# A change to a kernel

A Trainium2 kernel in raw Bass. Each change is traced through the code before it is run; then its result is given, and at the end why.

## The inputs

From the reference program:

~~~python
kernel_name = 'mk_conv_seq_d1_conv_nhwc512_a6ee92'
_drawn_inputs = setup_inputs
def setup_inputs(seed: int = 0):
    np.random.seed(seed)
    _w = jnp.asarray
    def _rec_inputs():
        import jax
        import jax.numpy as jnp
        _gk = jax.random.key(seed)
        x = 7.22e-05 + 1 * jax.random.normal(jax.random.fold_in(_gk, 1), (16, 32, 32, 512), jnp.float32)
        return x
    x = _rec_inputs()
    def _L0_conv_setup():
        import jax, jax.numpy as jnp
        import numpy as np
        N_HEADS = 8
        D_HEAD = 64
        SCALE = D_HEAD ** (-0.5)
        key = jax.random.key(seed)
        k1, k2, k3 = jax.random.split(key, 3)
        B, H, W, C = (16, 32, 32, 512)
        ft = jax.random.normal(k1, (B, H, W, C), dtype=jnp.float32)
        w_qkv = jax.random.normal(k2, (C, N_HEADS * D_HEAD * 3), dtype=jnp.float32) * C ** (-0.5)
        b_qkv = jnp.zeros((N_HEADS * D_HEAD * 3,), dtype=jnp.float32)
        w_out = jax.random.normal(k3, (N_HEADS * D_HEAD, C), dtype=jnp.float32) * (N_HEADS * D_HEAD) ** (-0.5)
        b_out = jnp.zeros((C,), dtype=jnp.float32)
        return {'ft': ft, 'w_qkv': w_qkv, 'b_qkv': b_qkv, 'w_out': w_out, 'b_out': b_out}
    _L0_conv_all = _L0_conv_setup()
    _L0_conv_in = {k: v for k, v in _L0_conv_all.items() if k in ('w_qkv', 'b_qkv', 'w_out', 'b_out', )}
    del _L0_conv_all
    return {
        "x": x,
        "L0_conv_w_qkv": _L0_conv_in["w_qkv"],
        "L0_conv_b_qkv": _L0_conv_in["b_qkv"],
        "L0_conv_w_out": _L0_conv_in["w_out"],
        "L0_conv_b_out": _L0_conv_in["b_out"],
    }
def setup_inputs(seed=0):
    import zlib
    import numpy as np
    out = dict(_drawn_inputs(seed))
    spreads = {'L0_conv_b_qkv': (0.0, 0.1), 'L0_conv_b_out': (0.0, 0.1)}
    factors = {}
    for name, (base, spread) in spreads.items():
        noise = np.random.default_rng([zlib.crc32(name.encode()), seed]).standard_normal(out[name].shape)
        drawn = base * np.exp(spread * noise) if base else spread * noise
        out[name] = jnp.asarray(drawn.astype(out[name].dtype))
    for name, factor in factors.items():
        out[name] = (out[name] * factor).astype(out[name].dtype)
    return out
~~~

## The kernel

This version passes the check below.

~~~python
import math
from contextlib import ExitStack
import concourse.bass as bass
from concourse import mybir
P = 128
BATCH, HEIGHT, WIDTH, CH = 16, 32, 32, 512
TOKENS = HEIGHT * WIDTH
HEADS, DIM = 8, 64
SCALE = DIM ** -0.5
PROB_BIAS = 8 * math.log(2)
QKV = 3 * DIM
TOKEN_TILES = TOKENS // P
CH_TILES = CH // P
HALF = 512
HALVES = TOKENS // HALF
Q_TILES = HALF // P
UNITS = HEADS * HALVES
UNIT = 4
STEPS = UNITS * UNIT
KEYS_PER_STEP = 2
X_SLOTS, Y_SLOTS, O_SLOTS, HI_SLOTS, LO_SLOTS = 2, 3, 3, 4, 2
V_GROUP = HEADS // 2
V_WIDTH = 2 * DIM + 2
PV_W = DIM + 1
SCORE_BANKS, PV_BANK, RING_BANKS, FILL_BANKS = (0, 1, 2), 6, (4, 5), (3, 7)
SCORE_TILES = STEPS * KEYS_PER_STEP
TERMS = 3 * CH_TILES
FIRST_SLOT, LAST_SLOT = -17, STEPS + 12
LOOP_SLOT = 16
X_TRANSPOSE_SLOT = (-17, -17, -16, -15, -14, -13, -12, -11)
O_TRANSPOSE_SLOT = (62, 63, 64, 65, 66, 67, 68, 71)
PROJECT_SLOT = (64, 66, 67, 68, 71, 74, 75, 76)
V_SLOT = ((-14, -13, -12, -9, -6, -5, -4, -1), (15, 18, 19, 20, 23, 26, 27, 28))
Y_BIAS_SLOT = (40, 44, 48, 66, 68, 70, 71, 74)
def qk_parts(h, half):
    begin = 8 * (h - 1)
    if half == 0:
        return [(begin - 3, 0, 4), (begin - 2, 4, TERMS)]
    if h == 1:
        return [(begin + 1, 0, TERMS)]
    return [(begin, 0, 6), (begin + 1, 6, TERMS)]
MAX_TILES = (((0,), (1,)), ((2,), (3,)), ((4, 5), (6,)), ((7,), ()))
def fills_of_slot(c):
    parts = []
    for h in range(HEADS):
        for half in range(HALVES):
            parts += [(("qk", h, half), first, last) for at, first, last in qk_parts(h, half) if at == c]
    for group in range(2):
        parts += [(("v", group, t), 0, TERMS) for t in range(TOKEN_TILES) if V_SLOT[group][t] == c]
    parts += [(("project", t), 0, TERMS) for t in range(TOKEN_TILES) if PROJECT_SLOT[t] == c]
    return parts
def completed_in_slot(c):
    return [w for w, _, last in fills_of_slot(c) if last == TERMS]
def ring_early(c):
    u, at = divmod(c + 5, UNIT)
    return [("row_max", u, n // 2, n % 2) for n in MAX_TILES[at][0]] if 0 <= u < UNITS else []
def ring_late(c):
    u, at = divmod(c + 5, UNIT)
    if not 0 <= u < UNITS:
        return []
    return [("row_max", u, n // 2, n % 2) for n in MAX_TILES[at][1]] + ([("shift", u)] if at == 3 else [])
def transposes_of_slot(c):
    return ([("x_transpose", t) for t in range(TOKEN_TILES) if X_TRANSPOSE_SLOT[t] == c]
            + [("o_transpose", t) for t in range(TOKEN_TILES) if O_TRANSPOSE_SLOT[t] == c])
CANONICAL = range(FIRST_SLOT, LAST_SLOT + 1)
def rank(w):
    kind = w[0]
    if kind == "row_max":
        return (w[1] * Q_TILES + w[2]) * HALVES + w[3]
    if kind == "qk":
        return w[1] * HALVES + w[2]
    if kind == "v":
        return w[1] * TOKEN_TILES + w[2]
    return w[1]
PER_BATCH = {"row_max": UNITS * Q_TILES * HALVES, "shift": UNITS, "qk": HEADS * HALVES, "v": 2 * TOKEN_TILES,
             "x_transpose": TOKEN_TILES, "o_transpose": TOKEN_TILES, "project": TOKEN_TILES}
def in_order(of_slot):
    begun = []
    for b in range(BATCH):
        for c in CANONICAL:
            begun += [((STEPS * b + c, phase, b, n), b, w) for phase, work in enumerate(of_slot(c)) for n, w in enumerate(work)]
    return [(b, w) for _, b, w in sorted(begun)]
RING_ORDER = in_order(lambda c: (ring_early(c), ring_late(c)))
FILL_ORDER = in_order(lambda c: ([w for w, first, _ in fills_of_slot(c) if first == 0], transposes_of_slot(c)))
FILL_PIECES = in_order(lambda c: (fills_of_slot(c), [(w, 0, TERMS) for w in transposes_of_slot(c)]))
def banks_in_turn():
    steady = [w for b, w in RING_ORDER if b == 5]
    first = RING_ORDER.index((5, steady[0]))
    banks = {w: RING_BANKS[(RING_ORDER.index((5, w)) - first) % len(RING_BANKS)] for w in steady}
    full, of = dict.fromkeys(FILL_BANKS, -1), {}
    for n, (b, (w, first, last)) in enumerate(FILL_PIECES):
        if first == 0:
            of[b, w] = min(FILL_BANKS, key=lambda k: full[k])
        full[of[b, w]] = n if last == TERMS else len(FILL_PIECES)
        assert 3 >= b or b >= BATCH - 1 or last < TERMS or of[b, w] == of[b - 1, w], (b, w)
    return {**banks, **{w: k for (b, w), k in of.items() if b == 5}}
BANK_OF = banks_in_turn()
def before_in_bank():
    found, latest = {}, {}
    for order in (RING_ORDER, FILL_ORDER):
        for b, w in order:
            bank = BANK_OF[w]
            if bank in latest:
                found[b, w] = (latest[bank][0] - b, latest[bank][1])
            latest[bank] = (b, w)
    return found
BEFORE_IN_BANK = before_in_bank()
def score_bank(n):
    return SCORE_BANKS[n % len(SCORE_BANKS)]
def tiles_since(n):
    return next(d for d in range(1, SCORE_TILES) if score_bank((n - d) % SCORE_TILES) == score_bank(n))
POOL_STEPS = (0, 1, 2, 4, 5, 6)
def on_pool(s):
    return s % 8 in POOL_STEPS
def low_parts(g):
    whole, rest = divmod(g + 1, 8)
    return whole * sum(on_pool(t) == on_pool(g) for t in range(8)) + sum(on_pool(t) == on_pool(g) for t in range(rest))
LOW_PARTS = {who: STEPS // 8 * sum(on_pool(t) == who for t in range(8)) for who in (False, True)}
def wait_for(engine, semaphore, i, per_batch, n):
    if isinstance(i, int):
        if i * per_batch + n > 0:
            engine.wait_ge(semaphore, i * per_batch + n)
    else:
        assert n > 0, n
        engine.wait_ge(semaphore, i * per_batch + n)
def slots(batches):
    return {"first": [(c, (0,)) for c in range(FIRST_SLOT, LOOP_SLOT)],
            "loop": [(c, (0, 1)) for c in range(LOOP_SLOT, LOOP_SLOT + STEPS)],
            "last": [(c, (0,)) for c in range(LOOP_SLOT, LAST_SLOT + 2)]}[batches]
def step_of(g, rels):
    return divmod(g, STEPS) if g // STEPS in rels else None
def attention_block(nc: bass.Bass, x, w_qkv, b_qkv, w_out, b_out, out):
    f32, f32r, f16 = mybir.dt.float32, mybir.dt.float32r, mybir.dt.float16
    ALU, ACT, AX = mybir.AluOpType, mybir.ActivationFunctionType, mybir.AxisListType
    x_tok = x.rearrange("b h w c -> b (h w) c")
    out_tok = out.rearrange("b h w c -> b (h w) c")
    with ExitStack() as ctx:
        def sb(name, shape, dt):
            return ctx.enter_context(nc.sbuf_tensor(name, shape, dt))
        def sem(name):
            return ctx.enter_context(nc.semaphore(name))
        wqkv_hi = sb("wqkv_hi", [P, CH_TILES, HEADS * QKV], f32r)
        wqkv_lo = sb("wqkv_lo", [P, CH_TILES, HEADS * QKV], f32r)
        wout_hi = sb("wout_hi", [P, CH_TILES, CH], f32r)
        wout_lo = sb("wout_lo", [P, CH_TILES, CH], f32r)
        xT_hi = sb("xT_hi", [P, CH_TILES, TOKENS], f32r)
        xT_lo = sb("xT_lo", [P, CH_TILES, TOKENS], f32r)
        oT_hi = sb("oT_hi", [P, O_SLOTS, CH_TILES, P], f32r)
        oT_lo = sb("oT_lo", [P, O_SLOTS, CH_TILES, P], f32r)
        x_in = sb("x_in", [P, X_SLOTS, CH], f32)
        o_heads = sb("o_heads", [P, TOKEN_TILES, CH], f32)
        v_parts = sb("v_parts", [P, TOKEN_TILES, HEADS, V_WIDTH], f16)
        k_lo_hi = sb("k_lo_hi", [P, 2, TOKENS], f32r)
        k_shift = sb("k_shift", [P, 2, TOKENS], f32r)
        q_hi_hi = sb("q_hi_hi", [P, 2, TOKENS], f32r)
        q_shift = sb("q_shift", [P, 2, TOKENS], f32r)
        p_full = sb("p_full", [P, 2, KEYS_PER_STEP, HALF], f32)
        p_hi = sb("p_hi", [P, HI_SLOTS, KEYS_PER_STEP, HALF], f16)
        p_lo = sb("p_lo", [P, LO_SLOTS, KEYS_PER_STEP, HALF], f16)
        y_tile = sb("y_tile", [P, Y_SLOTS, CH], f32)
        identity = sb("identity", [P, P], f32)
        qk_bias = sb("qk_bias", [P, HEADS], f32)
        v_bias = sb("v_bias", [P, CH_TILES], f32)
        out_bias = sb("out_bias", [P, CH], f32)
        minus_block = sb("minus_block", [Q_TILES, Q_TILES, P], f32)
        max_parts = sb("max_parts", [P, 2, Q_TILES, 2], f32)
        row_max = sb("row_max", [P, 2, Q_TILES], f32)
        prob_bias = sb("prob_bias", [P, 1], f32)
        inv_sum = sb("inv_sum", [P, Q_TILES], f32)
        stage = o_heads
        zeros = p_full[:, 0, 0, 0:P]
        bias_hi, bias_lo = k_lo_hi[:, 0, 0:CH], k_lo_hi[:, 1, 0:CH]
        psum = ctx.enter_context(nc.psum_tensor("psum", [P, 8, HALF], f32))
        pv = psum[:, PV_BANK, 0:Q_TILES * PV_W].rearrange("p (t e) -> p t e", e=PV_W)
        def bank(w):
            return psum[:, BANK_OF[w], :]
        def scores(s, n):
            return psum[:, score_bank(KEYS_PER_STEP * s + n), :]
        weights_in = sem("weights_in")
        consts_in = sem("consts_in")
        w_hi_done = sem("w_hi_done")
        w_lo_done = sem("w_lo_done")
        bias_product = sem("bias_product")
        bias_ready = sem("bias_ready")
        consts_ready = sem("consts_ready")
        fixed_ready = sem("fixed_ready")
        x_loaded = [sem(f"x_loaded{k}") for k in range(X_SLOTS)]
        y_loaded = [sem(f"y_loaded{t}") for t in range(TOKEN_TILES)]
        y_stored = [sem(f"y_stored{t}") for t in range(TOKEN_TILES)]
        y_biased = sem("y_biased")
        ready = {kind: sem(f"{kind}_ready") for kind in PER_BATCH}
        hi_done = {kind: sem(f"{kind}_hi_done") for kind in ("qk", "v", "x_transpose", "o_transpose")}
        done = {kind: sem(f"{kind}_done") for kind in PER_BATCH}
        max_joined = sem("max_joined")
        k_shift_ready = [sem(f"k_shift_ready{k}") for k in range(HALVES)]
        q_hi_hi_ready = [sem(f"q_hi_hi_ready{k}") for k in range(HALVES)]
        scores_ready = sem("scores_ready")
        exp_done = sem("exp_done")
        p_lo_ready = [sem(f"p_lo_ready{k}") for k in range(2)]
        DVE, POOL = False, True
        pv_done = sem("pv_done")
        inv_ready = sem("inv_ready")
        o_ready = sem("o_ready")
        zeroed = sem("zeroed")
        block = ctx.enter_context(nc.Block())
        def key_tile(step, n):
            return KEYS_PER_STEP * (step % UNIT) + n
        def wait_work(engine, signal, i, r, w):
            wait_for(engine, signal[w[0]], i, PER_BATCH[w[0]], r * PER_BATCH[w[0]] + rank(w) + 1)
        def wait_low(engine, i, g):
            wait_for(engine, p_lo_ready[on_pool(g)], i, LOW_PARTS[on_pool(g)], low_parts(g))
        @block.sync
        def _(sp):
            w_view = w_qkv.rearrange("(c p) n -> p c n", p=P)
            wo_view = w_out.rearrange("(c p) n -> p c n", p=P)
            for c in range(CH_TILES):
                for n in range(2):
                    sp.dma_start(stage[:, 2 * c + n, :], w_view[:, c, n * HALF:(n + 1) * HALF]).then_inc(weights_in, 16)
            with nc.allow_non_contiguous_dma(reason="biases, once"):
                sp.dma_start(qk_bias[:, :], b_qkv.rearrange("(h e) -> e h", e=QKV)[0:P, :]).then_inc(consts_in, 16)
                for parity in range(2):
                    sp.dma_start(v_bias[parity * DIM:(parity + 1) * DIM, :],
                                 b_qkv.rearrange("(c h e) -> h e c", h=2, e=QKV)[parity, 2 * DIM:QKV, :]).then_inc(consts_in, 16)
            sp.dma_start(out_bias[:, :], b_out.rearrange("(o n) -> o n", o=1).broadcast_to([P, CH])).then_inc(consts_in, 16)
            def x_load(b, t):
                if b > 0 or t >= X_SLOTS:
                    wait_for(sp, ready["x_transpose"], b, TOKEN_TILES, t - X_SLOTS + 1)
                sp.dma_start(x_in[:, t % X_SLOTS, :], x_tok[b, t * P:(t + 1) * P, :]).then_inc(x_loaded[t % X_SLOTS], 16)
            def copy_hi(b, h, half):
                cols = slice(half * HALF, (half + 1) * HALF)
                wait_for(sp, hi_done["qk"], b, PER_BATCH["qk"], rank(("qk", h, half)) + 1)
                sp.dma_start(q_hi_hi[DIM:P, h % 2, cols].bitcast(f32),
                             q_hi_hi[0:DIM, h % 2, cols].bitcast(f32)).then_inc(q_hi_hi_ready[half], 16)
                sp.dma_start(k_shift[DIM:P, h % 2, cols].bitcast(f32),
                             k_lo_hi[DIM:P, h % 2, cols].bitcast(f32)).then_inc(k_shift_ready[half], 16)
            def y_load(b, t):
                if t >= Y_SLOTS:
                    wait_for(sp, y_stored[t - Y_SLOTS], b, 16, 16)
                else:
                    last = max(u for u in range(TOKEN_TILES) if u % Y_SLOTS == t)
                    wait_for(sp, y_stored[last], b, 16, 0)
                sp.dma_start(y_tile[:, t % Y_SLOTS, :], x_tok[b, t * P:(t + 1) * P, :]).then_inc(y_loaded[t], 16)
            def y_store(b, t):
                wait_for(sp, done["project"], b, TOKEN_TILES, t + 1)
                sp.dma_start(out_tok[b, t * P:(t + 1) * P, :], y_tile[:, t % Y_SLOTS, :]).then_inc(y_stored[t], 16)
            for t in range(X_SLOTS):
                x_load(0, t)
            sp.wait_ge(w_lo_done, 8)
            for c in range(CH_TILES):
                sp.dma_start(stage[:, c, :], w_view[:, c, 2 * HALF:3 * HALF]).then_inc(weights_in, 16)
                sp.dma_start(stage[:, 4 + c, :], wo_view[:, c, :]).then_inc(weights_in, 16)
            for g in range(FIRST_SLOT, STEPS * (BATCH - 1) + LAST_SLOT + 2):
                for b in range(BATCH):
                    c = g - STEPS * b
                    if not FIRST_SLOT <= c <= LAST_SLOT + 1:
                        continue
                    for w in completed_in_slot(c):
                        if w[0] == "qk":
                            copy_hi(b, w[1], w[2])
                    for t in range(TOKEN_TILES):
                        if PROJECT_SLOT[t] == c:
                            y_store(b, t)
                            if t + Y_SLOTS < TOKEN_TILES:
                                y_load(b, t + Y_SLOTS)
                        if X_TRANSPOSE_SLOT[t] == c:
                            if t + X_SLOTS < TOKEN_TILES:
                                x_load(b, t + X_SLOTS)
                            elif b + 1 < BATCH:
                                x_load(b + 1, t + X_SLOTS - TOKEN_TILES)
                        if t < Y_SLOTS and Y_BIAS_SLOT[t] - 4 == c:
                            y_load(b, t)
            for t in range(TOKEN_TILES):
                sp.wait_ge(y_stored[t], 16 * BATCH)
        @block.gpsimd
        def _(pool):
            nc.gpsimd.memset(identity[:, :], 0.0).then_inc(consts_ready, 1)
            nc.gpsimd.memset(minus_block[:, :, :], 0.0).then_inc(consts_ready, 1)
            pool.wait_ge(consts_ready, 2)
            nc.gpsimd.affine_select(out=identity[:, :], in_=identity[:, :], compare_op=ALU.not_equal, fill=1.0,
                                    base=0, pattern=[[-1, P]], channel_multiplier=1).then_inc(consts_ready, 1)
            nc.gpsimd.affine_select(out=minus_block[:, :, :], in_=minus_block[:, :, :], compare_op=ALU.not_equal,
                                    fill=-1.0, base=0, pattern=[[-1, Q_TILES], [0, P]],
                                    channel_multiplier=1).then_inc(consts_ready, 1)
            pool.wait_ge(bias_ready, 1)
            def step_lo(i, g):
                wait_for(pool, exp_done, i, SCORE_TILES, KEYS_PER_STEP * (g + 1))
                wait_for(pool, pv_done, i, STEPS, g + 1 - LO_SLOTS)
                nc.gpsimd.tensor_tensor(p_lo[:, g % LO_SLOTS, :, :], p_full[:, g % 2, :, :],
                                        p_hi[:, g % HI_SLOTS, :, :], ALU.subtract).then_inc(p_lo_ready[POOL], 1)
            def y_bias(i, r, t):
                wait_for(pool, y_loaded[t], i, 16, 16 * (r + 1))
                nc.gpsimd.tensor_tensor(y_tile[:, t % Y_SLOTS, :], y_tile[:, t % Y_SLOTS, :], out_bias[:, :],
                                        ALU.add).then_inc(y_biased, 1)
            def run(i, part):
                for g, rels in slots(part):
                    if step_of(g, rels) is not None and on_pool(g):
                        step_lo(i, g)
                    for r in rels:
                        for t in range(TOKEN_TILES):
                            if Y_BIAS_SLOT[t] == g - STEPS * r:
                                y_bias(i, r, t)
            run(0, "first")
            with pool.Fori(0, BATCH - 1) as i:
                run(i, "loop")
            run(BATCH - 1, "last")
        @block.tensor
        def _(pe):
            pe.wait_ge(consts_ready, 4)
            pe.wait_ge(w_lo_done, 2 * TOKEN_TILES + CH_TILES)
            pe.wait_ge(fixed_ready, 1)
            for c in range(CH_TILES):
                cols = slice(c * P, (c + 1) * P)
                nc.tensor.matmul(psum[:, FILL_BANKS[0], :], bias_hi[:, cols], wout_hi[:, c, :], start=c == 0, stop=False)
                nc.tensor.matmul(psum[:, FILL_BANKS[0], :], bias_hi[:, cols], wout_lo[:, c, :], start=False, stop=False)
                last = nc.tensor.matmul(psum[:, FILL_BANKS[0], :], bias_lo[:, cols], wout_hi[:, c, :], start=False,
                                        stop=c == CH_TILES - 1)
            last.then_inc(bias_product, 1)
            pe.wait_ge(bias_ready, 1)
            def claim(i, r, w):
                if isinstance(i, int):
                    if (i + r, w) in BEFORE_IN_BANK:
                        d, before = BEFORE_IN_BANK[i + r, w]
                        wait_work(pe, done, i, r + d, before)
                else:
                    for b in range(BATCH - 1):
                        assert BEFORE_IN_BANK[b + r, w] == BEFORE_IN_BANK[r + 5, w], (b, r, w, BEFORE_IN_BANK[b + r, w])
                    d, before = BEFORE_IN_BANK[r + 5, w]
                    wait_work(pe, done, i, r + d, before)
            def three_terms(a_hi, a_lo, b_hi, b_lo):
                return [pair for c in range(CH_TILES) for pair in
                        ((a_hi(c), b_hi(c)), (a_hi(c), b_lo(c)), (a_lo(c), b_hi(c)))]
            def terms_of(w):
                if w[0] == "qk":
                    toks = slice(w[2] * HALF, (w[2] + 1) * HALF)
                    cols = slice(w[1] * QKV, w[1] * QKV + 2 * DIM)
                    return three_terms(lambda c: wqkv_hi[:, c, cols], lambda c: wqkv_lo[:, c, cols],
                                       lambda c: xT_hi[:, c, toks], lambda c: xT_lo[:, c, toks])
                if w[0] == "v":
                    toks = slice(w[2] * P, (w[2] + 1) * P)
                    heads = slice(w[1] * V_GROUP, (w[1] + 1) * V_GROUP)
                    def v_cols(weights):
                        return lambda c: weights[:, c, :].rearrange("p (h e) -> p h e", e=QKV)[:, heads, 2 * DIM:QKV]
                    return three_terms(lambda c: xT_hi[:, c, toks], lambda c: xT_lo[:, c, toks],
                                       v_cols(wqkv_hi), v_cols(wqkv_lo))
                slot = w[1] % O_SLOTS
                return three_terms(lambda c: oT_hi[:, slot, c, :], lambda c: oT_lo[:, slot, c, :],
                                   lambda c: wout_hi[:, c, :], lambda c: wout_lo[:, c, :])
            def fill(i, r, w, first, last):
                if first == 0:
                    claim(i, r, w)
                    source = {"qk": ("x_transpose", 4 * w[-1] + 3), "v": ("x_transpose", w[-1]),
                              "project": ("o_transpose", w[-1])}[w[0]]
                    wait_work(pe, done, i, r, source)
                width = V_GROUP * DIM if w[0] == "v" else HALF
                for n, (a, b) in list(enumerate(terms_of(w)))[first:last]:
                    matmul = nc.tensor.matmul(bank(w)[:, 0:width], a, b, start=n == 0, stop=n == TERMS - 1)
                if last == TERMS:
                    matmul.then_inc(ready[w[0]], 1)
            def transpose(i, r, w):
                claim(i, r, w)
                t = w[1]
                if w[0] == "x_transpose":
                    wait_for(pe, x_loaded[t % X_SLOTS], i, TOKEN_TILES // X_SLOTS * 16,
                             16 * (TOKEN_TILES // X_SLOTS * r + t // X_SLOTS + 1))
                    src = x_in[:, t % X_SLOTS, :]
                else:
                    wait_for(pe, o_ready, i, UNITS, UNITS * r + UNITS - 1 + t // Q_TILES)
                    src = o_heads[:, t, :]
                for c in range(CH_TILES):
                    last = nc.tensor.transpose(bank(w)[:, c * P:(c + 1) * P], src[:, c * P:(c + 1) * P], identity[:, :])
                last.then_inc(ready[w[0]], 1)
            def row_max_tile(i, r, w):
                _, u, q_tile, k_half = w
                h, half = divmod(u, HALVES)
                claim(i, r, w)
                wait_work(pe, done, i, r, ("qk", h, 1))
                wait_for(pe, q_hi_hi_ready[half], i, HEADS * 16, (HEADS * r + h + 1) * 16)
                q0 = half * HALF + q_tile * P
                nc.tensor.matmul(bank(w), q_hi_hi[:, h % 2, q0:q0 + P],
                                 k_lo_hi[:, h % 2, k_half * HALF:(k_half + 1) * HALF],
                                 start=True, stop=True).then_inc(ready["row_max"], 1)
            def shift_tile(i, r, w):
                u = w[1]
                claim(i, r, w)
                wait_for(pe, max_joined, i, UNITS, UNITS * r + u + 1)
                nc.tensor.transpose(bank(w)[0:Q_TILES, 0:P], row_max[:, u % 2, :],
                                    identity[:, :]).then_inc(ready["shift"], 1)
            def ring(i, r, w):
                if w[0] == "row_max":
                    row_max_tile(i, r, w)
                else:
                    shift_tile(i, r, w)
            def step_scores(i, g):
                r, s = divmod(g, STEPS)
                u = s // UNIT
                h, half = divmod(u, HALVES)
                if s % UNIT == 0:
                    wait_work(pe, done, i, r, ("shift", u))
                    if half == 0:
                        for k in range(HALVES):
                            wait_for(pe, k_shift_ready[k], i, HEADS * 16, (HEADS * r + h + 1) * 16)
                cols = slice(half * HALF, (half + 1) * HALF)
                for n in range(KEYS_PER_STEP):
                    tile = KEYS_PER_STEP * s + n
                    wait_for(pe, exp_done, i, SCORE_TILES, SCORE_TILES * r + tile + 1 - tiles_since(tile))
                    keys = slice(key_tile(s, n) * P, (key_tile(s, n) + 1) * P)
                    nc.tensor.matmul(scores(s, n), k_lo_hi[:, h % 2, keys], q_hi_hi[:, h % 2, cols],
                                     start=True, stop=False)
                    nc.tensor.matmul(scores(s, n), k_shift[:, h % 2, keys], q_shift[:, h % 2, cols],
                                     start=False, stop=True).then_inc(scores_ready, 1)
            def step_pv(i, g):
                r, s = divmod(g, STEPS)
                u = s // UNIT
                h = u // HALVES
                if s % (V_GROUP * HALVES * UNIT) == 0:
                    wait_work(pe, done, i, r, ("v", h // V_GROUP, TOKEN_TILES - 1))
                if s % UNIT == 0:
                    wait_for(pe, o_ready, i, UNITS, UNITS * r + u)
                wait_for(pe, exp_done, i, SCORE_TILES, KEYS_PER_STEP * (g + 1))
                wait_low(pe, i, g)
                for n in range(KEYS_PER_STEP):
                    kt = key_tile(s, n)
                    for qt in range(Q_TILES):
                        qs = slice(qt * P, (qt + 1) * P)
                        hi, lo = p_hi[:, s % HI_SLOTS, n, qs], p_lo[:, s % LO_SLOTS, n, qs]
                        nc.tensor.matmul(pv[:, qt, :], hi, v_parts[:, kt, h, DIM:DIM + PV_W],
                                         start=kt == 0 and qt == 0, stop=False, skip_group_check=True)
                        nc.tensor.matmul(pv[:, qt, 0:DIM], hi, v_parts[:, kt, h, 0:DIM],
                                         start=False, stop=False, skip_group_check=True)
                        last = nc.tensor.matmul(pv[:, qt, :], lo, v_parts[:, kt, h, DIM:DIM + PV_W],
                                                start=False, stop=kt == TOKEN_TILES - 1, skip_group_check=True)
                last.then_inc(pv_done, 1)
            def run(i, part):
                for g, rels in slots(part):
                    for r in rels:
                        for w in ring_early(g - STEPS * r):
                            ring(i, r, w)
                    for r in rels:
                        for piece in fills_of_slot(g - STEPS * r):
                            fill(i, r, *piece)
                    if step_of(g + 1, rels) is not None:
                        step_scores(i, g + 1)
                    for r in rels:
                        for w in ring_late(g - STEPS * r):
                            ring(i, r, w)
                    for r in rels:
                        for w in transposes_of_slot(g - STEPS * r):
                            transpose(i, r, w)
                    if step_of(g - 1, rels) is not None:
                        step_pv(i, g - 1)
            run(0, "first")
            with pe.Fori(0, BATCH - 1) as i:
                run(i, "loop")
            run(BATCH - 1, "last")
        @block.scalar
        def _(act):
            for n in range(2 * TOKEN_TILES):
                rnd, slot = divmod(n, 8)
                if slot == 0:
                    act.wait_ge(weights_in, 128 * (rnd + 1))
                if rnd == 0:
                    c, part = divmod(slot, 2)
                    dst = wqkv_hi[:, c, part * HALF:(part + 1) * HALF]
                elif slot < CH_TILES:
                    dst = wqkv_hi[:, slot, 2 * HALF:3 * HALF]
                else:
                    dst = wout_hi[:, slot - CH_TILES, :]
                nc.scalar.copy(dst, stage[:, slot, :]).then_inc(w_hi_done, 1)
            act.wait_ge(consts_in, 64)
            act.wait_ge(fixed_ready, 1)
            for c in range(CH_TILES):
                nc.scalar.activation(bias_hi[:, c * P:(c + 1) * P], zeros, ACT.Identity, bias=v_bias[:, c:c + 1]).then_inc(w_hi_done, 1)
            def transposed_hi(i, r, w):
                t = w[1]
                wait_work(act, ready, i, r, w)
                dst = xT_hi[:, :, t * P:(t + 1) * P] if w[0] == "x_transpose" else oT_hi[:, t % O_SLOTS, :, :]
                nc.scalar.copy(dst, bank(w).rearrange("p (c k) -> p c k", c=CH_TILES)).then_inc(hi_done[w[0]], 1)
            def qk_hi(i, r, w):
                _, h, half = w
                cols = slice(half * HALF, (half + 1) * HALF)
                wait_work(act, ready, i, r, w)
                wait_for(act, scores_ready, i, SCORE_TILES, SCORE_TILES * r + 8 * KEYS_PER_STEP * (h - 1))
                nc.scalar.activation(q_hi_hi[0:DIM, h % 2, cols], bank(w)[0:DIM, :], ACT.Identity,
                                     bias=qk_bias[0:DIM, h:h + 1])
                nc.scalar.activation(k_lo_hi[DIM:P, h % 2, cols], bank(w)[DIM:P, :], ACT.Identity,
                                     bias=qk_bias[DIM:P, h:h + 1]).then_inc(hi_done["qk"], 1)
            def v_hi(i, r, w):
                _, group, t = w
                wait_work(act, ready, i, r, w)
                heads = slice(group * V_GROUP, (group + 1) * V_GROUP)
                nc.scalar.copy(v_parts[:, t, heads, DIM:2 * DIM],
                               bank(w)[:, 0:V_GROUP * DIM].rearrange("p (h d) -> p h d", d=DIM)).then_inc(hi_done["v"], 1)
            def exp_step(i, g):
                s = g % STEPS
                if g >= 2 or not isinstance(i, int):
                    wait_low(act, i, g - 2)
                wait_for(act, pv_done, i, STEPS, g + 1 - HI_SLOTS)
                for n in range(KEYS_PER_STEP):
                    wait_for(act, scores_ready, i, SCORE_TILES, KEYS_PER_STEP * g + n + 1)
                    nc.scalar.activation(p_full[:, s % 2, n, :], scores(s, n), ACT.Exp, scale=SCALE, bias=prob_bias[:, :])
                    nc.scalar.activation(p_hi[:, s % HI_SLOTS, n, :], scores(s, n), ACT.Exp,
                                         scale=SCALE, bias=prob_bias[:, :]).then_inc(exp_done, 1)
            def run(i, part):
                for g, rels in slots(part):
                    if step_of(g, rels) is not None:
                        exp_step(i, g)
                    for r in rels:
                        for w in completed_in_slot(g - STEPS * r):
                            if w[0] == "qk":
                                qk_hi(i, r, w)
                            elif w[0] == "v":
                                v_hi(i, r, w)
                    for r in rels:
                        for w in transposes_of_slot(g - STEPS * r):
                            transposed_hi(i, r, w)
            run(0, "first")
            with act.Fori(0, BATCH - 1) as i:
                run(i, "loop")
            run(BATCH - 1, "last")
        @block.vector
        def _(dve):
            nc.vector.memset(k_shift[0:DIM, :, :].bitcast(f32), 0.0).then_inc(zeroed, 1)
            nc.vector.memset(q_shift[0:DIM, :, :].bitcast(f32), 0.0)
            nc.vector.memset(v_parts[:, :, :, 2 * DIM:V_WIDTH], 1.0)
            nc.vector.memset(zeros, 0.0)
            nc.vector.memset(prob_bias[:, :], PROB_BIAS)
            dve.wait_ge(zeroed, 1)
            nc.vector.memset(k_shift[0:Q_TILES, :, :].bitcast(f32), 1.0).then_inc(fixed_ready, 1)
            for n in range(2 * TOKEN_TILES):
                rnd, slot = divmod(n, 8)
                dve.wait_ge(w_hi_done, n + 1)
                if rnd == 0:
                    c, part = divmod(slot, 2)
                    where = (slice(None), c, slice(part * HALF, (part + 1) * HALF))
                    hi, lo = wqkv_hi[where], wqkv_lo[where]
                elif slot < CH_TILES:
                    where = (slice(None), slot, slice(2 * HALF, 3 * HALF))
                    hi, lo = wqkv_hi[where], wqkv_lo[where]
                else:
                    hi, lo = wout_hi[:, slot - CH_TILES, :], wout_lo[:, slot - CH_TILES, :]
                nc.vector.tensor_tensor(lo, stage[:, slot, :], hi.bitcast(f32), ALU.subtract).then_inc(w_lo_done, 1)
            dve.wait_ge(consts_in, 64)
            for c in range(CH_TILES):
                dve.wait_ge(w_hi_done, 2 * TOKEN_TILES + c + 1)
                cols = slice(c * P, (c + 1) * P)
                nc.vector.tensor_scalar(bias_lo[:, cols], bias_hi[:, cols].bitcast(f32), v_bias[:, c:c + 1], -1.0,
                                        ALU.subtract, ALU.mult).then_inc(w_lo_done, 1)
            dve.wait_ge(bias_product, 1)
            nc.vector.tensor_tensor(out_bias[:, :], psum[:, FILL_BANKS[0], :], out_bias[:, :], ALU.add).then_inc(bias_ready, 1)
            dve.wait_ge(consts_ready, 4)
            def transposed_lo(i, r, w):
                t = w[1]
                wait_work(dve, hi_done, i, r, w)
                toks = slice(t * P, (t + 1) * P)
                hi, lo = ((xT_hi[:, :, toks], xT_lo[:, :, toks]) if w[0] == "x_transpose"
                          else (oT_hi[:, t % O_SLOTS, :, :], oT_lo[:, t % O_SLOTS, :, :]))
                nc.vector.tensor_tensor(lo, bank(w).rearrange("p (c k) -> p c k", c=CH_TILES),
                                        hi.bitcast(f32), ALU.subtract).then_inc(done[w[0]], 1)
            def v_lo(i, r, w):
                _, group, t = w
                wait_work(dve, hi_done, i, r, w)
                heads = slice(group * V_GROUP, (group + 1) * V_GROUP)
                nc.vector.tensor_tensor(v_parts[:, t, heads, 0:DIM],
                                        bank(w)[:, 0:V_GROUP * DIM].rearrange("p (h d) -> p h d", d=DIM),
                                        v_parts[:, t, heads, DIM:2 * DIM], ALU.subtract).then_inc(done["v"], 1)
            def qk_lo(i, r, w):
                _, h, half = w
                src = bank(w)
                wait_work(dve, hi_done, i, r, w)
                cols = slice(half * HALF, (half + 1) * HALF)
                nc.vector.scalar_tensor_tensor(k_lo_hi[0:DIM, h % 2, cols], src[DIM:P, :], qk_bias[DIM:P, h:h + 1],
                                               k_lo_hi[DIM:P, h % 2, cols].bitcast(f32), ALU.add, ALU.subtract)
                nc.vector.scalar_tensor_tensor(q_shift[DIM:P, h % 2, cols], src[0:DIM, :], qk_bias[0:DIM, h:h + 1],
                                               q_hi_hi[0:DIM, h % 2, cols].bitcast(f32), ALU.add,
                                               ALU.subtract).then_inc(done["qk"], 1)
            def project_add(i, r, w):
                t = w[1]
                wait_for(dve, y_biased, i, TOKEN_TILES, TOKEN_TILES * r + t + 1)
                wait_work(dve, ready, i, r, w)
                y = y_tile[:, t % Y_SLOTS, :]
                nc.vector.tensor_tensor(y, bank(w), y, ALU.add).then_inc(done["project"], 1)
            def row_max_part(i, r, w):
                _, u, q_tile, k_half = w
                wait_work(dve, ready, i, r, w)
                nc.vector.reduce_max(max_parts[:, u % 2, q_tile, k_half:k_half + 1], bank(w),
                                     AX.X).then_inc(done["row_max"], 1)
                if (q_tile, k_half) == (Q_TILES - 1, 1):
                    wait_work(dve, done, i, r, w)
                    nc.vector.tensor_reduce(row_max[:, u % 2, :], max_parts[:, u % 2, :, :], AX.X,
                                            ALU.max).then_inc(max_joined, 1)
            def shift_rows(i, r, w):
                h, half = divmod(w[1], HALVES)
                wait_work(dve, ready, i, r, w)
                nc.vector.tensor_tensor(
                    q_shift[0:Q_TILES, h % 2, half * HALF:(half + 1) * HALF].rearrange("r (t q) -> r t q", q=P),
                    bank(w)[0:Q_TILES, 0:P].rearrange("r (o q) -> r o q", o=1).broadcast_to([Q_TILES, Q_TILES, P]),
                    minus_block[:, :, :], ALU.mult).then_inc(done["shift"], 1)
            def step_lo(i, g):
                s = g % STEPS
                wait_for(dve, exp_done, i, SCORE_TILES, KEYS_PER_STEP * (g + 1))
                wait_for(dve, pv_done, i, STEPS, g + 1 - LO_SLOTS)
                nc.vector.tensor_tensor(p_lo[:, s % LO_SLOTS, :, :], p_full[:, s % 2, :, :],
                                        p_hi[:, s % HI_SLOTS, :, :], ALU.subtract).then_inc(p_lo_ready[DVE], 1)
            def unit_output(i, g):
                r, s = divmod(g, STEPS)
                u = s // UNIT
                h, half = divmod(u, HALVES)
                wait_for(dve, pv_done, i, STEPS, g + 1)
                wait_for(dve, o_ready, i, UNITS, UNITS * r + u)
                if h == 0:
                    wait_for(dve, ready["o_transpose"], i, TOKEN_TILES, TOKEN_TILES * (r - 1) + Q_TILES * (half + 1))
                nc.vector.reciprocal(inv_sum[:, :].rearrange("p (t o) -> p t o", o=1),
                                     pv[:, :, DIM:PV_W]).then_inc(inv_ready, 1)
                wait_for(dve, inv_ready, i, UNITS, UNITS * r + u + 1)
                nc.vector.tensor_tensor(
                    o_heads[:, half * Q_TILES:(half + 1) * Q_TILES, h * DIM:(h + 1) * DIM], pv[:, :, 0:DIM],
                    inv_sum[:, :].rearrange("p (t o) -> p t o", o=1).broadcast_to([P, Q_TILES, DIM]),
                    ALU.mult).then_inc(o_ready, 1)
            def run(i, part):
                for g, rels in slots(part):
                    for r in rels:
                        for w in ring_early(g - STEPS * r):
                            row_max_part(i, r, w)
                    if step_of(g - 2, rels) is not None and (g - 2) % UNIT == UNIT - 1:
                        unit_output(i, g - 2)
                    if step_of(g, rels) is not None and not on_pool(g):
                        step_lo(i, g)
                    for r in rels:
                        for w in ring_late(g - STEPS * r):
                            if w[0] == "row_max":
                                row_max_part(i, r, w)
                            else:
                                shift_rows(i, r, w)
                    for r in rels:
                        for w in completed_in_slot(g - STEPS * r):
                            if w[0] == "qk":
                                qk_lo(i, r, w)
                            elif w[0] == "v":
                                v_lo(i, r, w)
                            else:
                                project_add(i, r, w)
                    for r in rels:
                        for w in transposes_of_slot(g - STEPS * r):
                            transposed_lo(i, r, w)
            run(0, "first")
            with dve.Fori(0, BATCH - 1) as i:
                run(i, "loop")
            run(BATCH - 1, "last")
_INPUTS = ["x", "L0_conv_w_qkv", "L0_conv_b_qkv", "L0_conv_w_out", "L0_conv_b_out"]
def kernel(**inputs):
    import numpy as np
    import concourse.bacc as bacc
    from concourse.bass_utils import run_bass_kernel_spmd
    nc = bacc.Bacc("TRN2", target_bir_lowering=False, num_devices=1)
    arrays, args = {}, []
    for name in _INPUTS:
        a = np.ascontiguousarray(inputs[name])
        arrays[f"in_{name}"] = a
        args.append(nc.dram_tensor(f"in_{name}", a.shape, mybir.dt.from_np(a.dtype), kind="ExternalInput").ap())
    result = nc.dram_tensor("result", (BATCH, HEIGHT, WIDTH, CH), mybir.dt.float32, kind="ExternalOutput").ap()
    attention_block(nc, *args, result)
    done = run_bass_kernel_spmd(nc, [arrays], core_ids=[0])
    return done.results[0]["result"]
~~~

## The check

Each version is built for the chip and then run in the instruction-level simulator with its race detector on. The run must end, and the outputs must be finite and agree with the reference within bounds. A version can fail by a data race, a semaphore race, a deadlock, NaN or inf, wrong values, a read of memory that it has not written, or a refusal by the build. The simulator fills memory that was never written with NaN and refuses most reads of bytes that still belong to an earlier tile. The race detector takes semaphore waits and drains, with what follows from them, as order. Queue order serves between TensorE's matmuls and transposes, except in the row-tile case below; on another engine it does not order a compute instruction's write after an earlier compute instruction's read, whatever the distance. It also counts as data races, when nothing orders them, two engines on one PSUM bank and 32-partition quadrant, reads included; two matmuls from different row tiles of one tiling mode into one bank and quadrant; and two Pool instructions in which different Q7 cores both read or both write the same 16 partitions, the cores being counted from each operand's start partition. A wait on an engine's compute instruction covers its earlier compute instructions. Most reads of SBUF or PSUM bytes last written under another tensor's name are refused, padding included.

## Change 1, to the kernel above

~~~diff
--- before.py
+++ after.py
@@ -25,13 +25,14 @@
 SCORE_BANKS, PV_BANK, RING_BANKS, FILL_BANKS = (0, 1, 2), 6, (4, 5), (3, 7)
 SCORE_TILES = STEPS * KEYS_PER_STEP
 TERMS = 3 * CH_TILES
-FIRST_SLOT, LAST_SLOT = -17, STEPS + 12
-LOOP_SLOT = 16
+FIRST_SLOT, LAST_SLOT = -17, STEPS + 39
+LOOP_SLOT = 46
 X_TRANSPOSE_SLOT = (-17, -17, -16, -15, -14, -13, -12, -11)
-O_TRANSPOSE_SLOT = (62, 63, 64, 65, 66, 67, 68, 71)
-PROJECT_SLOT = (64, 66, 67, 68, 71, 74, 75, 76)
-V_SLOT = ((-14, -13, -12, -9, -6, -5, -4, -1), (15, 18, 19, 20, 23, 26, 27, 28))
-Y_BIAS_SLOT = (40, 44, 48, 66, 68, 70, 71, 74)
+O_TRANSPOSE_SLOT = (62, 63, 64, 65, 67, 68, 69, 72)
+PROJECT_PARTS = (((64, 0, TERMS),), ((66, 0, TERMS),), ((67, 0, TERMS),), ((68, 0, TERMS),), ((71, 0, TERMS),),
+                 ((74, 0, 6), (76, 6, TERMS)), ((98, 0, 6), (99, 6, TERMS)), ((100, 0, 6), (103, 6, TERMS)))
+V_SLOT = ((-14, -13, -12, -9, -6, -5, -4, -1), (11, 15, 18, 20, 23, 26, 28, 31))
+Y_BIAS_SLOT = (54, 56, 58, 66, 69, 71, 73, 76)
 def qk_parts(h, half):
     begin = 8 * (h - 1)
     if half == 0:
@@ -47,10 +48,12 @@
             parts += [(("qk", h, half), first, last) for at, first, last in qk_parts(h, half) if at == c]
     for group in range(2):
         parts += [(("v", group, t), 0, TERMS) for t in range(TOKEN_TILES) if V_SLOT[group][t] == c]
-    parts += [(("project", t), 0, TERMS) for t in range(TOKEN_TILES) if PROJECT_SLOT[t] == c]
+    parts += [(("project", t), first, last) for t in range(TOKEN_TILES) for at, first, last in PROJECT_PARTS[t] if at == c]
     return parts
 def completed_in_slot(c):
     return [w for w, _, last in fills_of_slot(c) if last == TERMS]
+def at_end(c):
+    return c % 8 in (2, 7)
 def ring_early(c):
     u, at = divmod(c + 5, UNIT)
     return [("row_max", u, n // 2, n % 2) for n in MAX_TILES[at][0]] if 0 <= u < UNITS else []
@@ -81,8 +84,9 @@
             begun += [((STEPS * b + c, phase, b, n), b, w) for phase, work in enumerate(of_slot(c)) for n, w in enumerate(work)]
     return [(b, w) for _, b, w in sorted(begun)]
 RING_ORDER = in_order(lambda c: (ring_early(c), ring_late(c)))
-FILL_ORDER = in_order(lambda c: ([w for w, first, _ in fills_of_slot(c) if first == 0], transposes_of_slot(c)))
-FILL_PIECES = in_order(lambda c: (fills_of_slot(c), [(w, 0, TERMS) for w in transposes_of_slot(c)]))
+FILL_PIECES = in_order(lambda c: ([] if at_end(c) else fills_of_slot(c), [(w, 0, TERMS) for w in transposes_of_slot(c)],
+                                  fills_of_slot(c) if at_end(c) else []))
+FILL_ORDER = [(b, w) for b, (w, first, _) in FILL_PIECES if first == 0]
 def banks_in_turn():
     steady = [w for b, w in RING_ORDER if b == 5]
     first = RING_ORDER.index((5, steady[0]))
@@ -90,7 +94,7 @@
     full, of = dict.fromkeys(FILL_BANKS, -1), {}
     for n, (b, (w, first, last)) in enumerate(FILL_PIECES):
         if first == 0:
-            of[b, w] = min(FILL_BANKS, key=lambda k: full[k])
+            of[b, w] = FILL_BANKS[0] if w == ("project", 6) else min(FILL_BANKS, key=lambda k: full[k])
         full[of[b, w]] = n if last == TERMS else len(FILL_PIECES)
         assert 3 >= b or b >= BATCH - 1 or last < TERMS or of[b, w] == of[b - 1, w], (b, w)
     return {**banks, **{w: k for (b, w), k in of.items() if b == 5}}
@@ -258,7 +262,7 @@
                         if w[0] == "qk":
                             copy_hi(b, w[1], w[2])
                     for t in range(TOKEN_TILES):
-                        if PROJECT_SLOT[t] == c:
+                        if ("project", t) in completed_in_slot(c):
                             y_store(b, t)
                             if t + Y_SLOTS < TOKEN_TILES:
                                 y_load(b, t + Y_SLOTS)
@@ -435,9 +439,10 @@
                     for r in rels:
                         for w in ring_early(g - STEPS * r):
                             ring(i, r, w)
-                    for r in rels:
-                        for piece in fills_of_slot(g - STEPS * r):
-                            fill(i, r, *piece)
+                    if not at_end(g):
+                        for r in rels:
+                            for piece in fills_of_slot(g - STEPS * r):
+                                fill(i, r, *piece)
                     if step_of(g + 1, rels) is not None:
                         step_scores(i, g + 1)
                     for r in rels:
@@ -448,6 +453,10 @@
                             transpose(i, r, w)
                     if step_of(g - 1, rels) is not None:
                         step_pv(i, g - 1)
+                    if at_end(g):
+                        for r in rels:
+                            for piece in fills_of_slot(g - STEPS * r):
+                                fill(i, r, *piece)
             run(0, "first")
             with pe.Fori(0, BATCH - 1) as i:
                 run(i, "loop")
@@ -490,6 +499,13 @@
                 heads = slice(group * V_GROUP, (group + 1) * V_GROUP)
                 nc.scalar.copy(v_parts[:, t, heads, DIM:2 * DIM],
                                bank(w)[:, 0:V_GROUP * DIM].rearrange("p (h d) -> p h d", d=DIM)).then_inc(hi_done["v"], 1)
+            def fills_hi(i, g, rels):
+                for r in rels:
+                    for w in completed_in_slot(g - STEPS * r):
+                        if w[0] == "qk":
+                            qk_hi(i, r, w)
+                        elif w[0] == "v":
+                            v_hi(i, r, w)
             def exp_step(i, g):
                 s = g % STEPS
                 if g >= 2 or not isinstance(i, int):
@@ -504,15 +520,13 @@
                 for g, rels in slots(part):
                     if step_of(g, rels) is not None:
                         exp_step(i, g)
-                    for r in rels:
-                        for w in completed_in_slot(g - STEPS * r):
-                            if w[0] == "qk":
-                                qk_hi(i, r, w)
-                            elif w[0] == "v":
-                                v_hi(i, r, w)
+                    if not at_end(g):
+                        fills_hi(i, g, rels)
                     for r in rels:
                         for w in transposes_of_slot(g - STEPS * r):
                             transposed_hi(i, r, w)
+                    if at_end(g):
+                        fills_hi(i, g, rels)
             run(0, "first")
             with act.Fori(0, BATCH - 1) as i:
                 run(i, "loop")
@@ -601,6 +615,15 @@
                 wait_for(dve, pv_done, i, STEPS, g + 1 - LO_SLOTS)
                 nc.vector.tensor_tensor(p_lo[:, s % LO_SLOTS, :, :], p_full[:, s % 2, :, :],
                                         p_hi[:, s % HI_SLOTS, :, :], ALU.subtract).then_inc(p_lo_ready[DVE], 1)
+            def fills_lo(i, g, rels):
+                for r in rels:
+                    for w in completed_in_slot(g - STEPS * r):
+                        if w[0] == "qk":
+                            qk_lo(i, r, w)
+                        elif w[0] == "v":
+                            v_lo(i, r, w)
+                        else:
+                            project_add(i, r, w)
             def unit_output(i, g):
                 r, s = divmod(g, STEPS)
                 u = s // UNIT
@@ -631,17 +654,13 @@
                                 row_max_part(i, r, w)
                             else:
                                 shift_rows(i, r, w)
-                    for r in rels:
-                        for w in completed_in_slot(g - STEPS * r):
-                            if w[0] == "qk":
-                                qk_lo(i, r, w)
-                            elif w[0] == "v":
-                                v_lo(i, r, w)
-                            else:
-                                project_add(i, r, w)
+                    if not at_end(g):
+                        fills_lo(i, g, rels)
                     for r in rels:
                         for w in transposes_of_slot(g - STEPS * r):
                             transposed_lo(i, r, w)
+                    if at_end(g):
+                        fills_lo(i, g, rels)
             run(0, "first")
             with dve.Fori(0, BATCH - 1) as i:
                 run(i, "loop")
~~~

### Trace

1. The diff, in order.
- Constants: `LAST_SLOT` becomes 103 and `LOOP_SLOT` 46. O transposes 4 to 7 move to 67, 68, 69, 72. `PROJECT_PARTS` splits projects 5, 6, 7. V group 1 and `Y_BIAS_SLOT` move.
- `fills_of_slot` takes project pieces; `at_end(c)` is new.
- `FILL_PIECES` gains a third phase, and `FILL_ORDER` is derived from it.
- `("project", 6)` is forced into bank 3.
- SP stores y when a project completes.
- PE, ACT and DVE run fills last in slots 2 and 7 mod 8.

2. Slot coverage. "first" runs -17..45, the loop runs 46..109 with r = 0, 1, and "last" runs 46..104. With r=1 the loop sees c = -18..45, so batch b gets -17..45 from trip b-1 and 46..109 from trip b. Project 7 ends at 103, inside both. Scores run one step ahead (first to 46, loop from 47) and PV one behind (first to 44, loop from 45): no step is lost or doubled. `qk(7,0)` has pieces at 45 and 46, crossing the boundary in a fixed bank with fixed term numbers 0..3 and 4..11. SP's range ends at 64*15+105, which also covers 104.

3. Do the PE, ACT and DVE orders match the Python order? 64 is a multiple of 8, so `at_end(g)` equals `at_end(g - STEPS * r)`. PE issues fills then transposes normally, and transposes then fills in an end slot; phases 0/1/2 of `FILL_PIECES` say the same, with older batches first. ACT and DVE put `fills_hi` and `fills_lo` on the matching side of the transposes. Slot 50: x transpose 4, then v(0,0), on all three. Slot 63: o transpose 1, then v(0,7), on all three. The helpers are defined after the functions they call.

4. Can three fills be open over two banks? Project 5 is open 10..12 in next-batch numbering, with v(1,0) at 11. Project 7 is open 36..39, with `qk(6,0)` at 37..38. Project 6 occupies 34..35, after `qk(5,1)` closed at 33. Slot 53 has `qk(0,0)` and x transpose 7; slot 69 = 5 has `qk(2,0)` and o transpose 6; slot 72 = 8 has `qk(2,1)` and o transpose 7. At most two are ever open, so the minimum picks a closed bank, and the forced bank 3 at 34 is closed too. The Trainium skill's PSUM page says a starting matmul clears bits over its whole bank; open groups sit in different banks, so the split accumulations survive.

5. Do the bank assertions hold? From slot 34 of any batch ≥ 1: project 6 bank 3, project 7 bank 7, `qk(6,0)` bank 3, `qk(6,1)` bank 3 (38 is older than 39), `qk(7,0)` bank 7, x transpose 0 bank 3, x transpose 1 bank 7. The state is reset each batch, so it is periodic from batch 2; the assertion starts at b=4. Batch 0 lacks earlier projects, but using the batch-5 map on a subset of the same intervals adds no overlap.

6. Does `claim` in the loop agree for b=0? At c ≥ 46, x transpose 0 follows `qk(6,1)` and x transpose 1 follows `qk(7,0)`, both in batch 0, as in batch 5. `qk(7,0)` is claimed at 45, so with r=1: its predecessor is project 7 with d=-1, count 0*8+8 = 8 > 0. `qk(7,1)` at 48 follows x transpose 0 of the next batch, d=+1, which exists up to batch 15. Other register waits: `qk_hi` at r=0 meets only h=7, n=96; `unit_output` with h=0 occurs at g=69 and 73, r=1, n=4 and 8. All are positive.

7. Is an oT slot rewritten while a project still reads it? Slots are t%3. O transpose 3 (65) follows project 0 (64). Transpose 4 (67) follows project 1, at the end of 66. Transpose 5 (68) follows project 2 (67), 6 (69) follows 3 (68), and 7 (72) follows 4, at the end of 71. In the next batch transposes 0, 1, 2 at 126, 127, 128 follow projects 6, 7, 5 at 99, 103, 76. ACT's `wait_work(act, ready, i, r, w)` waits for a later PE instruction, and the skill's TensorE page says matmuls complete in program order. DVE's earlier read of the hi part is covered because the project waited on `done` of that transpose. No overlap is left.

8. O heads. Transposes 4..7 come after `unit_output(63)` at slot 65. The next batch's unit 1 output at 73 waits for eight `o_transpose` ready counts; transpose 7 is on PE at 72, before the PV work that depends on that output. Neither a race nor a cycle follows.

9. V group 1. First write at slot 11; the previous batch's last PV is at slot 1, and ACT waits on a later PE ready. Last write at the end of 31; PV(32) at slot 33 waits for `("v", 1, 7)`. The xT columns are overwritten only from 47. Counts rise with t, so rank matches increment order. Group 0's final tile at the end of -1 precedes PV(0) at slot 1.

10. The y ring, three slots. Loads 0..2 at 50, 52, 54 wait for stores 6, 7, 5 of the previous batch, made at slots 35, 39, 12. Bias 3 at 66 needs store 0 (64); bias 4 at 69 needs project 1 (66 end); bias 5 at 71 needs project 2 (67); bias 6 at 73 needs project 3 (68); bias 7 at 76 needs project 4 (71 end). Projects need their own bias: 3 at 68 after 66, 4 at 71 after 69, 5 at 76 after 71. Could Pool block what PE needs? Pool at 69 waits on PE slot 66 and DVE slot 66, which need Pool steps no later than 65. Each wait points backwards. `completed_in_slot` places each store and the dependent load at the finishing slot, and `y_store` waits for `done["project"]`, so split projects are not stored halfway.

11. SP blocking. At 66 it waits for project 1, placed after PE's PV(65). Row-max work at 67 needs copies issued at 62 and 65. The copy for `qk(2,1)` at 73 follows store 4 at 71, which needs DVE slot 71 only. No later SP operation feeds these waits.

12. ACT in an end slot with a v fill waits for it before `exp_step(g+1)`. PE had already issued scores(g+1) and PV(g-1), which need exp(g) and exp(g-1) at most. This also closes. PSUM reads stay ordered by ready, `hi_done`, `done`, and the next claim.

13. Weighing: no fault found. The riskiest new access is o transpose 4 writing oT slot 1 just after project 1's late fill at 66; PE order plus the `ready["o_transpose"]` wait closes it. Next is the forced bank, closed by its claim and the periodic map. The forecast is a pass.

Verdict before the run: it passes the check (chance of passing: 89 in 100).

### Result

The version passed the check.

## Why change 1 passed

A near version failed with a data race:

~~~text
RaceCondition: Single-core race (core 0)
READ(oT_hi) without proper synchronization with prior op WRITE(oT_hi) which is Activation instruction #373, but this READ is only synchronized with Activation instructions through #370.
Prior Instruction I-10206 : ACT TensorCopy wait:S[o_transpose_ready]>=R[Activation_tmp_10203] out=[dt.float32r@oT_hi_set+512:[[1536, 128], [1, 512]]] in=[dt.float32@psum_set+1536:[[4096, 128], [1, 512]]]  update:S[o_transpose_hi_done]++1
[cut]
~~~

From that version to this one:

~~~diff
--- before.py
+++ after.py
@@ -29,5 +29,5 @@
 LOOP_SLOT = 46
 X_TRANSPOSE_SLOT = (-17, -17, -16, -15, -14, -13, -12, -11)
-O_TRANSPOSE_SLOT = (62, 63, 64, 65, 66, 67, 68, 71)
+O_TRANSPOSE_SLOT = (62, 63, 64, 65, 67, 68, 69, 72)
 PROJECT_PARTS = (((64, 0, TERMS),), ((66, 0, TERMS),), ((67, 0, TERMS),), ((68, 0, TERMS),), ((71, 0, TERMS),),
                  ((74, 0, 6), (76, 6, TERMS)), ((98, 0, 6), (99, 6, TERMS)), ((100, 0, 6), (103, 6, TERMS)))
~~~

The place closest to breaking is oT slot 1, shared by token tiles 1, 4 and 7 (`t % O_SLOTS`). Project 1 reads it in slot 66, and 66 % 8 = 2 makes that an `at_end` slot, so PE issues the project after the slot's transposes.

The line that keeps this right is `O_TRANSPOSE_SLOT = (62, 63, 64, 65, 67, 68, 69, 72)`. PE then issues o transpose 4 after project 1. ACT writes the slot only after `ready["o_transpose"]` for transpose 4, and the Trainium skill's TensorE page says matmuls complete in program order, so the earlier read is covered.

The near version had transpose 4 at 66. There PE issues it first, and ACT may overwrite slot 1 before project 1 reads it: project 1 waits on `done` of o transpose 1 and on its bank's claim, and nothing holds ACT back until that read.

The message fits. Its write is at `oT_hi_set+512`, and a slot holds 4 * 128 = 512 elements, so this is slot 1; `psum_set+1536` is bank 3. The reader is not named; likely it is project 1. PE's scores wait in that slot reaches the first exp tile of step 66, which likely is #370, while #373 is likely the hi copy for transpose 4.

By the code, transpose 7 at 71 against project 4 (also an end slot) had the same fault (not run).

The rule comes from the code's order and the race message.

On a chip. No chip run of this version is shown, and a pass in the simulator leaves that open.

The trace in hindsight. The forecast was right. Step 7 decided it, and step 13 named as riskiest the very access that raced in the near version.

Step 9 is false in "the previous batch's last PV is at slot 1": `step_pv(i, g - 1)` runs step 63 at g = 64, which is slot 0. Its conclusion stands.

Step 11 is false in "needs copies issued at 62 and 65": row max at 67 is unit 2 of the next batch, h = 1, half 0. It waits for the q copy issued at 62, and for `qk(1,1)` through `done["qk"]`, not through the copy at 65.

The passing run settles, for the simulator, the forced bank 3, the y ring and SP blocking.

To carry over. When a change moves a reader to the end of a step, recheck every ring-slot writer scheduled in that same step: a refill on another engine must wait, directly or through other engines, on the last read or, for a compute instruction's read, on a later compute instruction or an explicit drain of the reader's engine.
